# A change to a kernel

A Trainium2 kernel in raw Bass. Each change is traced through the code before it is run; then its result is given, and at the end why.

## The inputs

The reference program's inputs, by name, type and shape:

~~~text
L0_attn_x: float32 [2, 4096, 512]
L0_attn_Wq: float32 [512, 512]
L0_attn_Wk: float32 [512, 512]
L0_attn_Wv: float32 [512, 512]
L0_attn_Wa: float32 [512, 16]
L0_attn_ba: float32 [16]
L0_attn_Wb: float32 [512, 16]
L0_attn_bb: float32 [16]
L0_attn_Wg: float32 [512, 512]
L0_attn_Wo: float32 [512, 512]
L0_attn_g_norm: float32 [512]
L0_ffn_slot_init: float32 [64, 512]
L0_ffn_slot_scale: float32 [64, 1]
L0_ffn_w1: float32 [256, 1024]
L0_ffn_b1: float32 [256]
L0_ffn_w2: float32 [64, 256]
L0_ffn_b2: float32 [64]
L0_ffn_gru_wih: float32 [1536, 512]
L0_ffn_gru_whh: float32 [1536, 512]
L0_ffn_gru_bih: float32 [1536]
L0_ffn_gru_bhh: float32 [1536]
L0_ffn_wv: float32 [512, 512]
L0_ffn_bv: float32 [512]
L0_ffn_wo: float32 [512, 512]
L0_ffn_bo: float32 [512]
L0_ffn_tau: float32 [1]
~~~

## The kernel

This version passes the check below. Parts that the changes do not touch are left out, as marked.

~~~python
import numpy as np
import concourse.bass as bass
from concourse import mybir
from concourse.alu_op_type import AluOpType as ALU
from contextlib import ExitStack
f32 = mybir.dt.float32
i32 = mybir.dt.int32
ACT = mybir.ActivationFunctionType
AX = mybir.AxisListType
B, T, D = 2, 4096, 512
H, HD = 16, 32
NS, HID = 64, 256
P = 128
KC = D // P
NT = T // P
CH = 32
NC = P // CH
BIG = -3.0e38
def build(nc, x, Wq, Wk, Wv, Wa, ba, Wb, bb, Wg, Wo, g_norm, slot_init, slot_scale, w1, b1, w2, b2,
          wih, whh, bih, bhh, wv, bv, wo, bo, tau, out):
    ctx = ExitStack()
    with ctx:
# ... lines 23 to 36 left out
        WK = 4 * D + 2 * H
        W_K, W_Q, W_G, W_AB, W_V = 0, D, 2 * D, 3 * D, 3 * D + 2 * H
# ... lines 39 to 48 left out
        before = sb("before", P)
        upto = sb("upto", P)
        after = sb("after", P)
# ... lines 52 to 78 left out
        dm = [sb(f"dm{b}", H * (HD + 1)) for b in range(B)]
        E = [sb(f"E{b}", D) for b in range(B)]
        uw = [sb(f"uw{b}", 2 * D) for b in range(B)]
# ... lines 82 to 85 left out
        pk = [sb(f"pk{b}", 2 * D) for b in range(B)]
# ... lines 87 to 96 left out
        glx = sb("glx", NC * B * H)
# ... lines 98 to 100 left out
        def bc(col):
            return col.unsqueeze(2).to_broadcast([P, H, HD])
        def allheads(mask):
            return mask.unsqueeze(1).to_broadcast([P, H, HD])
        SMALL = {}
        at = 0
        for name, n in [("stats", 6), ("mv", 2), ("vs", 1), ("rstd", 1), ("nm", 1), ("nmr", 1),
# ... lines 108 to 110 left out
            SMALL[name] = (at, n)
            at += n
# ... lines 113 to 147 left out
        T = {name: sem2(name) for name in "gram_ps uw_ps nn pt qg uw ql".split()}
# ... lines 149 to 152 left out
        gq_turn, y1_turn = sem2("gq_turn"), sem2("y1_turn")
# ... lines 154 to 176 left out
        y_at = [banks(3, 2), banks(6, 2)]
# ... lines 178 to 182 left out
        gq_at = [[banks(6, 1), banks(5, 1)], [banks(2, 1), banks(5, 1)]]
# ... lines 184 to 218 left out
        wih_region = [(kqT[0], 2), (kqT[1], 2), (qg[0], 2), (qg[1], 2), (uw[0], 2), (uw[1], 2)]
# ... lines 220 to 241 left out
        wvn = [pk[k // 2][:, (k % 2) * D:(k % 2 + 1) * D] for k in range(KC)]
# ... lines 243 to 259 left out
        x2_mid = whole(kqT[0]) + whole(kqT[1]) + whole(qg[0]) + whole(qg[1]) + whole(uw[0]) + whole(uw[1])
# ... lines 261 to 263 left out
        at_all = [vk[0][:, 0:2 * D], vk[1][:, 0:2 * D], pk[0], pk[1]]
# ... lines 265 to 270 left out
        def mid(e, m):
            o_pe, o_act, o_dve = 9 * m, 8 * m, 9 * m
            if e is nc.tensor:
                mm, tr = nc.tensor.matmul, nc.tensor.transpose
                def turn(h):
# ... lines 276 to 278 left out
                def gate_product(dst, j, c, n):
                    for k in range(KC):
                        if j == 0 and k % 2 == 0:
                            e.wait_ge(mid_act, o_act + 1 + k // 2)
                        last = mm(dst, giT[:, k * P:(k + 1) * P], wihT_at(k, j)[:, c:c + n], start=(k == 0), stop=(k == KC - 1))
                    last.then_inc(mid_pe, 1)
                def value(k):
                    return mm(Bk[1][:, :], hTT[:, k * P:(k + 1) * P], voT_at(k), start=(k == 0), stop=(k == KC - 1))
                e.wait_ge(mid_dve, o_dve + 1)
                turn(0)
                e.wait_ge(mid_dve, o_dve + 2)
                turn(1)
# ... lines 291 to 298 left out
                turn(0)
# ... lines 300 to 302 left out
                turn(1)
# ... lines 304 to 324 left out
        def _(sp):
# ... lines 326 to 342 left out
            def load_rest(part):
                if part == 0:
                    for e in range(2):
                        load(pk[e][:, :].rearrange("p (k n) -> p k n", k=2),
# ... lines 347 to 359 left out
            def load_weights():
                wk = w_all[:, :].rearrange("p (k n) -> p k n", k=KC)
                for at, n, w in ((W_K, D, Wk), (W_V, D, Wv), (W_Q, D, Wq), (W_G, D, Wg), (W_AB, H, Wa), (W_AB + H, H, Wb)):
                    loadw(wk[:, :, at:at + n], w.rearrange("(k p) n -> p k n", p=P))
# ... lines 364 to 410 left out
            def since(sem_, value):
                if not isinstance(value, int) or value > 0:
                    sp.wait_ge(sem_, value)
# ... lines 414 to 466 left out
            def drain_loads():
                for b in range(B):
                    sp.wait_ge(y1_turn[b], 2 * NC * NT)
                for g in range(3):
                    at_load(g)
                for b in range(B):
                    sp.wait_ge(ch_ps[b], NC * NT)
# ... lines 474 to 629 left out
        def _(pe):
            mm, tr = nc.tensor.matmul, nc.tensor.transpose
# ... lines 632 to 650 left out
            def gh_part(r):
                pe.wait_ge(wt_ev, HSJ + 2 + r)
                for k in range(KC):
                    last = mm(gh_at, hsT[:, k * P:(k + 1) * P], whh_ring[r % 2][:, k * P:(k + 1) * P],
                              start=(k == 0), stop=(k == KC - 1))
                last.then_inc(gh_ps, 1)
            def value_part(k):
# ... lines 658 to 662 left out
                for e in range(KC):
                    last = mm(vo_at, wvn[e][:, k * P:(k + 1) * P], woT_at(e), start=(e == 0), stop=(e == KC - 1))
                last.then_inc(vo_ps, 1)
            def value_bias():
                pe.wait_ge(set_dve, 2)
                pe.wait_ge(vo_ev, KC)
                for e in range(KC):
                    last = mm(vo_at, bvx[:, e * P:(e + 1) * P], woT_at(e), start=(e == 0), stop=(e == KC - 1))
# ... lines 671 to 685 left out
            def route_hidden(n):
                for b in range(B):
                    pe.wait_ge(S["rxnT"], both(n, b))
                    for j2 in range(2):
                        for k in range(KC):
                            last = mm(ST[b][:, j2 * P:(j2 + 1) * P], w1T[:, k * HID + j2 * P:k * HID + (j2 + 1) * P],
                                      xnT[b][:, k * P:(k + 1) * P], start=(k == 0), stop=(k == KC - 1))
                    last.then_inc(S["h_ps"], 1)
            def route_logits(n):
                for b in range(B):
# ... lines 696 to 698 left out
                    for j2 in range(2):
                        last = mm(lgr_at[b], hT[b][:, j2 * P:(j2 + 1) * P], w2T[:, j2 * NS:(j2 + 1) * NS],
                                  start=(j2 == 0), stop=(j2 == 1))
                    last.then_inc(S["lg_ps"], 1)
            def route_slots(n):
                for b in range(B):
                    pe.wait_ge(S["al"], both(n, b))
                    mm(A[0][b * NS:(b + 1) * NS, :], alpha[:, b * NS:(b + 1) * NS], rx[n % 4][b][:, :],
                       start=(n == 1), stop=True, skip_group_check=True).then_inc(sl_ps, 1)
# ... lines 708 to 714 left out
            mm(A[0][:, :], aT_in[0:NS, :], hs[0:NS, :], start=True, stop=True).then_inc(set_pe, 1)
# ... lines 716 to 740 left out
            mm(Bk[1][:, 0:1], sums[:, :], ones[:, 0:1], start=True, stop=True).then_inc(last_sums, 1)
            mid(pe, 0)
            def q32(t, r, col, n):
                return t[CH * r:CH * (r + 1), col:col + n]
            def eight(t):
                return t.rearrange("p (h e) -> p h e", h=H // 2)
            def since(sem_, value):
                if not isinstance(value, int) or value > 0:
                    pe.wait_ge(sem_, value)
# ... lines 750 to 755 left out
            def ffn(n):
                pe.wait_ge(at_in, 16 * n)
                free((n - 2, (S["x2"], both(n - 2, 0))), (n - 1, (S["qn"], both(n - 1, 1))))
                free((n - 2, (T["uw"][1], nth(n - 2, 1))), (n - 1, (S["va"], both(n - 1, 1))))
                for b in range(B):
                    mm(ffn_at[b], aT_in[b * NS:(b + 1) * NS, :], sv[b * NS:(b + 1) * NS, :], start=True, stop=True)\
# ... lines 762 to 769 left out
            def project(b, at, n, dst, ks):
                for k in ks:
                    last = mm(dst, xnT[b][:, k * P:(k + 1) * P], w_all[:, k * WK + at:k * WK + at + n],
# ... lines 773 to 812 left out
            def proj_g(n, b, part):
# ... lines 814 to 819 left out
                for k in range(KC):
                    at = k * WK + W_G + part * P
                    last = mm(g_at[b][:, part * P:(part + 1) * P], w_all[:, at:at + P], xnT[b][:, k * P:(k + 1) * P],
# ... lines 823 to 825 left out
            def cum(n):
                pe.wait_ge(S["la"], n)
                free((n - 1, (T["uw"][1], nth(n - 1, 0))), (n, (S["kn"], both(n, 1))))
                for k, mask in enumerate((before, upto, after)):
                    mm(cum_at[:, 2 * k * H:2 * (k + 1) * H], mask[:, :], gla[:, :], start=(k == 0), stop=False, skip_group_check=True)
                for hq in range(NC):
                    last = mm(q32(cum_at, hq, 6 * H, 2 * H), ones[:, 0:HD], glx[:, hq * 2 * H:(hq + 1) * 2 * H],
                              start=False, stop=True, skip_group_check=True)
                last.then_inc(S["cum_ps"], 1)
            def dec(n, b):
# ... lines 836 to 840 left out
                mm(dec_at[b], after[:, :], dr[b][:, :], start=True, stop=True).then_inc(S["dec_ps"], 1)
            def gram(n, b, piece):
                part = piece // 2
                if piece == 0:
                    pe.wait_ge(S["kt"], both(n, b))
                    pe.wait_ge(S["qt"], both(n, b))
                    if b == 0:
                        free((n - 1, (T["uw"][0], nth(n - 1, 0))), (n, (S["kn"], both(n, 0))))
                    else:
                        free((n, (S["e4"], n)))
                if piece == 2:
                    if b == 0:
                        free((n - 2, (S["top"], both(n - 2 + NT, 1))), (n - 1, (T["qg"][0], nth(n - 1, 0))))
                    else:
                        free((n - 1, (S["ysq"], both(n - 1, 0))), (n, (S["va"], both(n, 0))))
                for h in range(piece * NC, (piece + 1) * NC):
                    at = (h - part * H // 2) * 2 * HD
                    for c in range(NC):
                        last = mm(q32(gram_at[b][part], c, at, 2 * HD), q32(kqT[b], c, h * 2 * HD, HD),
                                  q32(kqT[b], c, h * 2 * HD, 2 * HD), start=True, stop=True)
                if piece % 2 == 1:
                    last.then_inc(T["gram_ps"][b], 1)
            def apply_uw(n, b, piece):
                part = piece // 2
                if piece == 0:
                    pe.wait_ge(e_in[b], 16 * n)
                    pe.wait_ge(S["va"], both(n, b))
                    pe.wait_ge(S["vb"], both(n, b))
                    pe.wait_ge(S["kp"], both(n, b))
                    if b == 0:
                        free((n + 1, (S["kn"], both(n + 1, 0))), (n - 1, (S["yv"], both(n - 1, 1))))
                    else:
                        free((n + 1, (S["kn"], both(n + 1, 1))), (n - 1, (S["top"], both(n - 1 + NT, 0))))
                if piece == 2:
                    if b == 0:
                        free((n + 1, (S["va"], both(n + 1, 0))), (n - 1, (S["x2"], both(n - 1, 1))))
                    else:
                        free((n, (S["yv"], both(n, 0))))
                for h in range(piece * NC, (piece + 1) * NC):
                    at = (h - part * H // 2) * 2 * HD
                    for c in range(NC):
                        last = mm(q32(uw_at[b][part], c, at, 2 * HD), q32(E[b], c, h * HD, HD),
                                  vk3[b][CH * c:CH * (c + 1), n % 2::2 - n % 2, h, :], start=True, stop=True)
                if piece % 2 == 1:
                    last.then_inc(T["uw_ps"][b], 1)
            def qe_T(n, b, part):
                if part == 0:
                    pe.wait_ge(S["qe"], both(n, b))
                    if b == 0:
                        free((n - 1, (S["rxnT"], both(n - 1 + NT, 1))), (n, (T["pt"][0], nth(n, 1))))
                    else:
                        free((n + 1, (S["draw"], both(n + 1, 0))), (n, (S["gate"], both(n, 0))))
                else:
                    if b == 0:
                        free((n + 1, (S["xnT"], both(n + 1, 0))), (n - 1, (T["qg"][1], nth(n - 1, 1))))
                    else:
                        free((n + 1, (S["draw"], both(n + 1, 1))), (n, (T["qg"][0], nth(n, 1))))
                for k in range(2):
                    hb = 2 * part + k
# ... lines 900 to 907 stand in the diff
                    pe.wait_ge(S["kd"], both(n, b))
                    if part == 0:
                        if b == 0:
                            free((n, (T["uw"][0], nth(n, 1))))
                            free((n + 1, (S["va"], both(n + 1, 1))), (n - 1, (T["uw"][1], nth(n - 1, 1))))
                        else:
                            free((n + 1, (T["pt"][0], nth(n + 1, 1))), (n - 1, (S["top"], both(n - 1 + NT, 1))))
# ... lines 915 to 936 stand in the diff
                    pe.wait_ge(y1_turn[b], 2 * NC * n)
                since(scp[b], NC * (n - 1) + c)
                x = (c + 1) % 2
                for hb in range(KC):
                    for hq in range(NC):
                        at = (hb * NC + c) * 2 * HD
                        last = mm(q32(y_at[b], hq, at, 2 * HD), q32(st[b], hq, x * P + hb * HD, HD), q32(qg[b], hq, at, 2 * HD),
                                  start=False, stop=True, skip_group_check=True)
                last.then_inc(ch_ps[b], 1)
            def y_norm(n, b):
                pe.wait_ge(S["sqs"], both(n, b))
                if b == 0:
                    free((n, (S["ysq"], both(n, 0))))
                else:
                    free((n, (S["ysq"], both(n, 1))))
                mm(ones_at[b], sq[b][:, 0:P], ones[:, 0:1], start=True, stop=True).then_inc(S["ones_ps"], 1)
            def out_proj(n, b, part):
# ... lines 954 to 959 left out
                last = mm(wo_at[b], gate[b][:, part * P:(part + 1) * P], w_out[:, part * D:(part + 1) * D],
# ... lines 961 to 970 left out
            def hidden(n, b, part):
# ... lines 972 to 977 left out
                for k in range(KC):
                    last = mm(h_at[b][:, part * P:(part + 1) * P], w1T[:, k * HID + part * P:k * HID + (part + 1) * P],
# ... lines 980 to 982 left out
            def logits(n, b):
                pe.wait_ge(S["hT"], both(n + NT, b))
                if b == 1:
                    free((n + 1, (T["qg"][0], nth(n + 1, 0))), (n, (S["rxnT"], both(n + NT, 1))))
                for j2 in range(2):
                    last = mm(lg_at[b], hT2[b][:, j2 * P:(j2 + 1) * P], w2T[:, j2 * NS:(j2 + 1) * NS],
                              start=(j2 == 0), stop=(j2 == 1))
                last.then_inc(S["lg_ps"], 1)
            def slots(n):
                pe.wait_ge(S["al"], both(n + NT, 1))
                free((n + 2, (T["pt"][1], nth(n + 2, 0))), (n + 1, (T["uw"][1], nth(n + 1, 0))), (n, (S["top"], both(n + NT, 0))))
                for b in range(B):
                    mm(slot_at[b * NS:(b + 1) * NS, :], alpha[:, b * NS:(b + 1) * NS], rxn[b][:, :], start=True, stop=True).then_inc(S["slot_ps"], 1)
            def alpha_T(n):
                pe.wait_ge(S["al"], both(n + NT, 1))
# ... lines 998 to 1008 stand in the diff
                chain(NT - 3, 0, 0)
                dec(NT - 2, 0)
                gram(NT - 2, 0, 2)
                chain(NT - 3, 0, 1)
                apply_uw(NT - 3, 1, 1)
                qe_T(NT - 3, 1, 0)
                chain(NT - 3, 0, 2)
                cum(NT - 2)
                gram(NT - 2, 0, 3)
                chain(NT - 3, 0, 3)
                dec(NT - 2, 1)
                gram(NT - 2, 1, 0)
                gram(NT - 2, 1, 1)
                gram(NT - 2, 1, 2)
                gram(NT - 2, 1, 3)
                out_proj(NT - 3, 0, 0)
# ... lines 1025 to 1043 stand in the diff
                proj_vb(NT - 2, 1, 0)
                chain(NT - 3, 1, 2)
                proj_vb(NT - 2, 1, 1)
                proj_g(NT - 2, 0, 0)
                chain(NT - 3, 1, 3)
                proj_g(NT - 2, 0, 1)
                proj_g(NT - 2, 1, 0)
                out_proj(NT - 3, 1, 0)
                out_proj(NT - 3, 1, 1)
                out_proj(NT - 3, 1, 2)
                y_norm(NT - 3, 1)
                proj_g(NT - 2, 1, 1)
                out_proj(NT - 3, 1, 3)
                alpha_T(NT - 4)
# ... lines 1058 to 1071 left out
                qe_T(NT - 2, 0, 0)
# ... lines 1073 to 1077 left out
                qe_T(NT - 2, 0, 1)
                logits(NT - 3, 0)
# ... lines 1080 to 1105 left out
                logits(NT - 3, 1)
# ... lines 1107 to 1115 left out
                dec(NT - 1, 1)
                cum(NT - 1)
                chain(NT - 2, 0, 2)
                gram(NT - 1, 0, 3)
                chain(NT - 2, 0, 3)
                gram(NT - 1, 1, 0)
                gram(NT - 1, 1, 1)
                qe_T(NT - 2, 1, 0)
                out_proj(NT - 2, 0, 0)
                gram(NT - 1, 1, 2)
                out_proj(NT - 2, 0, 1)
                y_norm(NT - 2, 0)
                out_proj(NT - 2, 0, 2)
                gram(NT - 1, 1, 3)
# ... lines 1130 to 1145 stand in the diff
                chain(NT - 2, 1, 1)
                proj_g(NT - 1, 0, 1)
                chain(NT - 2, 1, 2)
                proj_g(NT - 1, 1, 0)
                proj_vb(NT - 1, 1, 0)
                proj_vb(NT - 1, 1, 1)
                chain(NT - 2, 1, 3)
                proj_g(NT - 1, 1, 1)
                first_xT(NT, 0)
                proj_g(NT - 1, 0, 2)
                proj_g(NT - 1, 0, 3)
                out_proj(NT - 2, 1, 0)
                y_norm(NT - 2, 1)
                last_xT(NT - 2, 0)
# ... lines 1160 to 1179 left out
                qe_T(NT - 1, 0, 0)
                qe_T(NT - 1, 0, 1)
                logits(NT - 2, 0)
# ... lines 1183 to 1189 left out
                proj_k(NT, 1, 1)
                proj_k(NT, 1, 2)
                proj_q(NT, 1, 0)
                proj_k(NT, 1, 3)
                proj_q(NT, 1, 1)
                apply_uw(NT - 1, 0, 0)
                apply_uw(NT - 1, 0, 1)
                apply_uw(NT - 1, 0, 2)
                apply_uw(NT - 1, 0, 3)
                proj_q(NT, 1, 2)
                apply_gy(NT - 1, 0, 0)
                apply_gy(NT - 1, 0, 1)
                apply_gy(NT - 1, 0, 2)
                apply_gy(NT - 1, 0, 3)
# ... lines 1204 to 1213 stand in the diff
                gram(NT, 0, 1)
                chain(NT - 1, 0, 1)
                chain(NT - 1, 0, 2)
                gram(NT, 0, 2)
                chain(NT - 1, 0, 3)
                apply_uw(NT - 1, 1, 1)
                dec(NT, 1)
                cum(NT)
                gram(NT, 0, 3)
                gram(NT, 1, 0)
                gram(NT, 1, 1)
                gram(NT, 1, 2)
                gram(NT, 1, 3)
                qe_T(NT - 1, 1, 0)
                out_proj(NT - 1, 0, 0)
                qe_T(NT - 1, 1, 1)
# ... lines 1230 to 1240 stand in the diff
                apply_gy(NT - 1, 1, 5)
                apply_gy(NT - 1, 1, 6)
                proj_g(NT, 0, 0)
                apply_gy(NT - 1, 1, 7)
                slots(NT - 2)
                proj_g(NT, 0, 1)
                proj_vb(NT, 1, 0)
                chain(NT - 1, 1, 0)
                proj_g(NT, 1, 0)
                proj_g(NT, 1, 1)
                chain(NT - 1, 1, 1)
                chain(NT - 1, 1, 2)
                proj_g(NT, 0, 2)
                proj_vb(NT, 1, 1)
# ... lines 1255 to 1264 left out
                y_norm(NT - 1, 1)
# ... lines 1266 to 1268 left out
                qe_T(NT, 0, 0)
# ... lines 1270 to 1275 left out
                qe_T(NT, 0, 1)
# ... lines 1277 to 1280 left out
                logits(NT - 1, 0)
                apply_gy(NT, 0, 4)
                apply_gy(NT, 0, 5)
                apply_gy(NT, 0, 6)
                apply_gy(NT, 0, 7)
                qe_T(NT, 1, 0)
                chain(NT, 0, 0)
                apply_uw(NT, 1, 0)
                chain(NT, 0, 1)
                logits(NT - 1, 1)
                chain(NT, 0, 2)
                chain(NT, 0, 3)
                apply_uw(NT, 1, 1)
# ... lines 1294 to 1306 stand in the diff
                apply_gy(NT, 1, 5)
                apply_gy(NT, 1, 6)
                apply_gy(NT, 1, 7)
                slots(NT - 1)
                chain(NT, 1, 0)
                chain(NT, 1, 1)
                chain(NT, 1, 2)
                chain(NT, 1, 3)
                alpha_T(NT - 1)
                out_proj(NT, 1, 0)
                out_proj(NT, 1, 1)
                last_xT(NT, 0)
                y_norm(NT, 1)
# ... lines 1320 to 1323 left out
                logits(NT, 0)
# ... lines 1325 to 1327 left out
                logits(NT, 1)
                slots(NT)
                alpha_T(NT)
            def first_pe():
# ... lines 1332 to 1385 left out
                qe_T(1, 0, 0)
# ... lines 1387 to 1399 left out
                qe_T(1, 0, 1)
# ... lines 1401 to 1421 left out
                qe_T(1, 1, 0)
                gram(2, 0, 1)
                gram(2, 0, 2)
                gram(2, 0, 3)
                chain(1, 0, 1)
                dec(2, 1)
                cum(2)
                chain(1, 0, 2)
                gram(2, 1, 0)
                chain(1, 0, 3)
                apply_gy(1, 1, 0)
                qe_T(1, 1, 1)
                out_proj(1, 0, 0)
                gram(2, 1, 1)
                gram(2, 1, 2)
                out_proj(1, 0, 1)
# ... lines 1438 to 1448 stand in the diff
                ffn(3)
                apply_gy(1, 1, 6)
                apply_gy(1, 1, 7)
                proj_g(2, 0, 0)
                chain(1, 1, 0)
                proj_g(2, 0, 1)
                chain(1, 1, 1)
                proj_g(2, 1, 0)
                proj_vb(2, 1, 0)
                chain(1, 1, 2)
                proj_g(2, 1, 1)
                chain(1, 1, 3)
                proj_g(2, 0, 2)
# ... lines 1462 to 1465 left out
                y_norm(1, 1)
# ... lines 1467 to 1479 left out
                qe_T(2, 0, 0)
# ... lines 1481 to 1486 left out
                logits(1, 0)
                proj_q(3, 0, 0)
                first_xT(3, 1)
                qe_T(2, 0, 1)
# ... lines 1491 to 1517 left out
                logits(1, 1)
# ... lines 1519 to 1533 left out
                y_norm(2, 0)
                qe_T(2, 1, 0)
# ... lines 1536 to 1541 left out
                qe_T(2, 1, 1)
# ... lines 1543 to 1550 left out
                slots(1)
# ... lines 1552 to 1566 left out
                y_norm(2, 1)
# ... lines 1568 to 1590 left out
                logits(2, 0)
                proj_va(4, 1, 0)
                proj_q(4, 0, 3)
                proj_va(4, 1, 1)
                hidden(2, 1, 1)
                proj_k(4, 1, 0)
                proj_q(4, 1, 0)
                qe_T(3, 0, 0)
                proj_k(4, 1, 1)
                proj_q(4, 1, 1)
                proj_k(4, 1, 2)
                proj_k(4, 1, 3)
                apply_uw(3, 0, 0)
                apply_uw(3, 0, 1)
                apply_uw(3, 0, 2)
# ... lines 1606 to 1624 stand in the diff
                chain(3, 0, 1)
                qe_T(3, 1, 0)
                chain(3, 0, 2)
                gram(4, 0, 2)
                chain(3, 0, 3)
                cum(4)
                dec(4, 1)
                gram(4, 0, 3)
                gram(4, 1, 0)
                out_proj(3, 0, 0)
                gram(4, 1, 1)
                out_proj(3, 0, 1)
                gram(4, 1, 2)
                gram(4, 1, 3)
                y_norm(3, 0)
                apply_gy(3, 1, 0)
# ... lines 1641 to 1650 stand in the diff
                apply_gy(3, 1, 6)
                apply_gy(3, 1, 7)
                slots(2)
                chain(3, 1, 0)
                proj_g(4, 0, 0)
                proj_g(4, 0, 1)
                ffn(5)
                chain(3, 1, 1)
                proj_vb(4, 1, 0)
                chain(3, 1, 2)
                chain(3, 1, 3)
                proj_g(4, 1, 0)
                proj_vb(4, 1, 1)
                last_xT(3, 0)
# ... lines 1665 to 1670 left out
                y_norm(3, 1)
# ... lines 1672 to 1689 left out
                qe_T(4, 0, 0)
                hidden(3, 1, 0)
                qe_T(4, 0, 1)
                logits(3, 0)
# ... lines 1694 to 1715 left out
            def step_pe(p, q, r, s):
# ... lines 1717 to 1726 left out
                if s is not None:
                    logits(s, 1)
# ... lines 1729 to 1738 left out
                    chain(r, 0, 3)
                if q is not None:
                    cum(q)
                    dec(q, 1)
                    gram(q, 0, 2)
                    gram(q, 0, 3)
                    gram(q, 1, 0)
                    gram(q, 1, 1)
                if r is not None:
                    qe_T(r, 1, 0)
                    y_norm(r, 0)
                    qe_T(r, 1, 1)
                if q is not None:
                    gram(q, 1, 2)
# ... lines 1753 to 1765 stand in the diff
                    apply_gy(r, 1, 5)
                    apply_gy(r, 1, 6)
                    apply_gy(r, 1, 7)
                if s is not None:
                    slots(s)
                if p is not None:
                    ffn(p)
                if r is not None:
                    chain(r, 1, 0)
                if q is not None:
                    proj_g(q, 0, 0)
                    proj_g(q, 0, 1)
                if r is not None:
                    chain(r, 1, 1)
# ... lines 1780 to 1796 left out
                if r is not None:
                    out_proj(r, 1, 0)
                    out_proj(r, 1, 1)
                    y_norm(r, 1)
# ... lines 1801 to 1819 left out
                if q is not None:
                    qe_T(q, 0, 0)
                    qe_T(q, 0, 1)
# ... lines 1823 to 1829 left out
                if r is not None:
                    logits(r, 0)
# ... lines 1832 to 1863 left out
            mm(lg_at[0][:, 0:1], sums[:, :], ones[:, 0:1], start=True, stop=True).then_inc(last_sums, 1)
            mid(pe, 1)
            for i in range(NT):
                if i % (NT // 4) == 0:
                    pe.wait_ge(at_x[i // (NT // 4)], 16)
                at = i % (NT // 4) * P
                for b in range(B):
                    if i >= 2:
                        pe.wait_ge(S["x1"], both(NT + i - 1, b))
                    mm(f2_bank[i % 2][b][:, :], at_all[i // (NT // 4)][b * NS:(b + 1) * NS, at:at + P], sv[b * NS:(b + 1) * NS, :],
                       start=True, stop=True).then_inc(S["ffn_ps"], 1)
        @block.scalar
        def _(sc):
# ... lines 1877 to 1927 left out
            def since(sem_, value):
                if not isinstance(value, int) or value > 0:
                    sc.wait_ge(sem_, value)
# ... lines 1931 to 1971 left out
            def y_mean(n, b):
                sc.wait_ge(S["ones_ps"], both(n, b))
                since(S["yrs"], both(n - 1, b))
                act(s(b, "yv"), ones_at[b], ACT.Identity, bias=eps[:, 0:1], scale=1.0 / D).then_inc(S["yv"], 1)
            def decay_exp(n):
                sc.wait_ge(S["cum_ps"], n)
                since(S["kp"], both(n - 1, 1))
                since(S["qe"], both(n - 1, 1))
                since(S["qaT"], both(n - 1, 1))
                since(S["kd"], both(n - 1, 1))
                act(e4, cum_at, ACT.Exp).then_inc(S["e4"], 1)
            def dec_exp(n, b):
                sc.wait_ge(S["dec_ps"], both(n, b))
# ... lines 1985 to 1994 stand in the diff
                    .then_inc(T["ql"][b], 1)
            def slot_copy(n):
                if n == NT:
                    return
                sc.wait_ge(S["slot_ps"], both(n, 1))
                since(S["sla"], n - 1)
                act(slt[:, :], slot_at, ACT.Copy).then_inc(S["slc"], 1)
            def y_square(n, b):
                sc.wait_ge(S["y3"], both(n, b))
                since(S["ones_ps"], both(n - 1, b))
                act(heads(sq[b]), heads(y_at[b], 2)[:, :, 0:HD], ACT.Square).then_inc(S["ysq"], 1)
            def last_normal(n, b):
                if n == NT and b == 0:
# ... lines 2008 to 2030 left out
            def last_act():
# ... lines 2032 to 2035 left out
                move_uw(NT - 3, 1, 0)
# ... lines 2037 to 2041 left out
                move_uw(NT - 3, 1, 1)
# ... lines 2043 to 2065 left out
                move_va(NT - 1, 0)
                gates_exp(NT - 1)
                key_square(NT - 1, 1)
                move_va(NT - 1, 1)
                move_uw(NT - 2, 0, 0)
                move_uw(NT - 2, 0, 1)
                gates_ln(NT - 1)
                move_gq(NT - 2, 0, 0)
                move_gq(NT - 2, 0, 1)
                query_square(NT - 1, 1)
                last_exp(NT - 3, 1)
                move_uw(NT - 2, 1, 0)
                dec_exp(NT - 1, 0)
                dec_exp(NT - 1, 1)
# ... lines 2080 to 2087 stand in the diff
                first_normal(NT, 0)
                move_vb(NT - 1, 1)
                y_square(NT - 2, 1)
                last_move(NT - 2, 0)
                y_mean(NT - 2, 1)
                move_xT(NT, 0)
                gate_of(NT - 1, 0)
                last_aT(NT - 3)
                gate_of(NT - 1, 1)
                last_normal(NT - 2, 1)
                last_gelu(NT - 2, 0)
                key_square(NT, 0)
                move_vb(NT, 0)
                last_move(NT - 2, 1)
# ... lines 2102 to 2109 left out
                move_uw(NT - 1, 0, 0)
                move_uw(NT - 1, 0, 1)
# ... lines 2112 to 2118 left out
                move_uw(NT - 1, 1, 0)
# ... lines 2120 to 2123 left out
                move_uw(NT - 1, 1, 1)
# ... lines 2125 to 2137 left out
                move_uw(NT, 0, 0)
                move_uw(NT, 0, 1)
# ... lines 2140 to 2143 left out
                move_uw(NT, 1, 0)
# ... lines 2145 to 2148 left out
                move_uw(NT, 1, 1)
# ... lines 2150 to 2165 left out
            def first_act():
# ... lines 2167 to 2196 left out
                move_uw(1, 0, 0)
                move_uw(1, 0, 1)
# ... lines 2199 to 2203 left out
                move_uw(1, 1, 0)
# ... lines 2205 to 2208 left out
                move_uw(1, 1, 1)
# ... lines 2210 to 2233 left out
                move_uw(2, 0, 0)
                key_square(3, 1)
                move_uw(2, 0, 1)
# ... lines 2237 to 2241 left out
                move_uw(2, 1, 0)
# ... lines 2243 to 2247 left out
                move_uw(2, 1, 1)
# ... lines 2249 to 2275 left out
                move_uw(3, 0, 0)
                move_uw(3, 0, 1)
# ... lines 2278 to 2282 left out
                move_uw(3, 1, 0)
# ... lines 2284 to 2288 left out
                move_uw(3, 1, 1)
# ... lines 2290 to 2311 left out
                move_uw(4, 0, 0)
                move_va(5, 1)
                last_gelu(3, 1)
                move_uw(4, 0, 1)
# ... lines 2316 to 2319 left out
            def step_act(p, q, r, s):
                if r is not None:
                    move_gq(r, 0, 0)
                    move_gq(r, 0, 1)
                if q is not None:
                    query_square(q, 1)
                if r is not None:
                    move_uw(r, 1, 0)
                if s is not None:
                    last_exp(s, 1)
                if q is not None:
                    dec_exp(q, 0)
                if r is not None:
                    y_square(r, 0)
                if q is not None:
                    decay_exp(q)
# ... lines 2336 to 2343 stand in the diff
                    slot_copy(s)
                if q is not None:
                    move_vb(q, 1)
                if p is not None:
                    first_normal(p, 0)
                if s is not None:
                    last_aT(s)
                if r is not None:
                    y_square(r, 1)
                if p is not None:
                    move_xT(p, 0)
                if r is not None:
                    y_mean(r, 1)
# ... lines 2357 to 2379 left out
                if q is not None:
                    move_uw(q, 0, 0)
                    move_uw(q, 0, 1)
# ... lines 2383 to 2398 left out
        def _(pl):
# ... lines 2400 to 2427 left out
            def since(sem_, value):
                if not isinstance(value, int) or value > 0:
                    pl.wait_ge(sem_, value)
# ... lines 2431 to 2455 left out
            def beta_mask(n, b):
# ... lines 2457 to 2459 left out
                own(g.tensor_tensor(D33[b][:, :, 1:HD + 1], allheads(tri[:, :]), bc(gbe[:, b * H:(b + 1) * H]), ALU.mult))
            def decay_mask(n, b):
                pl.wait_ge(S["draw"], both(n, b))
                g.tensor_tensor(D33[b][:, :, 1:HD + 1], heads(dr[b]), D33[b][:, :, 1:HD + 1], ALU.mult).then_inc(S["d33"], 1)
# ... lines 2464 to 2468 left out
            def key_written(n, b):
# ... lines 2470 to 2473 left out
                since(y1_turn[b], 2 * NC * (n - 1))
                g.tensor_tensor(heads(pk[b], 2)[:, :, HD:2 * HD], heads(kn[b]), bc(s(b, "bel")), ALU.mult).then_inc(S["kd"], 1)
# ... lines 2476 to 2481 left out
            def query_decayed(n, b):
                pl.wait_ge(S["e4"], n)
                pl.wait_ge(S["qn"], both(n, b))
                since(y1_turn[b], 2 * NC * (n - 1))
# ... lines 2486 to 2755 left out
        def _(ve):
# ... lines 2757 to 2818 left out
            def top_of(n, b, logits):
                lg, rep = lgt[b][:, 0:NS], lgt[b][:, NS:2 * NS]
                ve.wait_ge(S["lg_ps"], both(n, b))
                own(stt(lg, logits, itau[:, :], b2s[:, :], ALU.mult, ALU.add))
# ... lines 2823 to 2915 left out
            def since(sem_, value):
                if not isinstance(value, int) or value > 0:
                    ve.wait_ge(sem_, value)
# ... lines 2919 to 2943 left out
            def gates_decay(n):
# ... lines 2945 to 2948 left out
                tt(glx[:, :].rearrange("p (q x c) -> p q x c", q=NC, c=NC),
                   gla.rearrange("p (x q) -> p q x", q=NC).unsqueeze(3).to_broadcast([P, NC, B * KC, NC]),
                   chunk[:, 0:P:CH].unsqueeze(1).unsqueeze(1).to_broadcast([P, NC, B * KC, NC]), ALU.mult).then_inc(S["la"], 1)
# ... lines 2952 to 2973 left out
            def key_turn(n, b):
                since(T["gram_ps"][b], 2 * (n - 1))
                ve.wait_ge(S["kn"], both(n, b))
                v.transpose(heads(kqT[b], 2)[:, :, 0:HD], heads(kn[b])).then_inc(S["kt"], 1)
            def query_turn(n, b):
                since(T["gram_ps"][b], 2 * (n - 1))
                ve.wait_ge(S["qn"], both(n, b))
                v.transpose(heads(kqT[b], 2)[:, :, HD:2 * HD], heads(qs[b])).then_inc(S["qt"], 1)
            def some(part):
                return slice(part * H // 2, (part + 1) * H // 2)
            def eight(t):
                return t.rearrange("p (h e) -> p h e", h=H // 2)
            def coupling(n, b, part):
                ve.wait_ge(T["gram_ps"][b], nth(n, part))
                if part == 0:
                    ve.wait_ge(S["d33"], both(n, b))
                    since(n_out, 32 * (n - 1))
                stt(heads(nn[b])[:, some(part), :], eight(gram_at[b][part])[:, :, 0:HD], -1.0, D33[b][:, some(part), 0:HD],
# ... lines 2992 to 2998 stand in the diff
                if first == 1:
                    ve.wait_ge(n_in, 32 * n)
                    v.memset(yblk[:, 0:2 * D:CH + 1], 1.0)
                N = nblk.rearrange("p (s t) -> p s t", s=CH)
                Y = yblk.rearrange("p (r t) -> p r t", r=CH)
                for s_ in range(first, last):
                    rows, cols = s_, CH - 1 - s_
                    o = outer[:, 0:rows * cols].rearrange("p (r t) -> p r t", r=rows)
                    own(tt(o, Y[:, 0:rows, s_:s_ + 1].to_broadcast([P, rows, cols]),
                           N[:, s_:s_ + 1, s_ + 1:CH].to_broadcast([P, rows, cols]), ALU.mult))
                    ins = tt(Y[:, 0:rows, s_ + 1:CH], Y[:, 0:rows, s_ + 1:CH], o, ALU.add)
                    if s_ < CH - 2:
                        own(ins)
                    else:
                        ins.then_inc(inv, 1)
            def chunk_kept(n, b, part):
                ve.wait_ge(T["ql"][b], nth(n, part))
                if part == 0:
                    ve.wait_ge(S["qaT"], both(n, b))
                    since(ch_ps[b], NC * (n - 1))
                tt(heads(qg[b], 2)[:, some(part), HD:2 * HD], eight(gq_at[b][part])[:, :, HD:2 * HD],
                   heads(qa[b][:, D:2 * D])[:, some(part), :], ALU.add).then_inc(T["qg"][b], 1)
            def state(n, b, c):
                ve.wait_ge(ch_ps[b], NC * (n - 1) + c + 1)
                new = y_at[b].rearrange("p (k c e) -> p k c e", k=KC, c=NC)[:, :, c, HD:2 * HD]
                v.transpose(st[b][:, (c % 2) * P:(c % 2 + 1) * P].rearrange("p (k e) -> p k e", k=KC), new).then_inc(scp[b], 1)
            def gated(n, b):
                ve.wait_ge(ch_ps[b], NC * n)
                ve.wait_ge(S["gate"], both(n, b))
                tt(heads(gate[b]), heads(y_at[b], 2)[:, :, 0:HD], heads(gate[b]), ALU.mult).then_inc(S["y3"], 1)
# ... lines 3029 to 3597 left out
~~~

## The check

Each version is built for the chip and then run in the instruction-level simulator with its race detector on. The run must end, and the outputs must be finite and agree with the reference within bounds. A version can fail by a data race, a semaphore race, a deadlock, NaN or inf, wrong values, a read of memory that it has not written, or a refusal by the build. The simulator fills memory that was never written with NaN and refuses most reads of bytes that still belong to an earlier tile. The race detector takes semaphore waits and drains, with what follows from them, as order. Queue order serves between TensorE's matmuls and transposes, except in the row-tile case below; on another engine it does not order a compute instruction's write after an earlier compute instruction's read, whatever the distance. It also counts as data races, when nothing orders them, two engines on one PSUM bank and 32-partition quadrant, reads included; two matmuls from different row tiles of one tiling mode into one bank and quadrant; and two Pool instructions in which different Q7 cores both read or both write the same 16 partitions, the cores being counted from each operand's start partition. A wait on an engine's compute instruction covers its earlier compute instructions. Most reads of SBUF or PSUM bytes last written under another tensor's name are refused, padding included.

## Change 1, to the kernel above

~~~diff
--- before.py
+++ after.py
@@ -900,8 +900,8 @@
                     mm(eight(gq_at[b][part])[:, k * NC:(k + 1) * NC, 0:HD], qa[b][:, hb * P:(hb + 1) * P],
                        ident[:, :].rearrange("p (c e) -> p c e", c=NC), start=(k == 0), stop=False, skip_group_check=True)
             def apply_gy(n, b, piece):
-                part, r = piece // NC, piece % NC
-                turn = 2 * NC * (n - 1) + piece
+                part, r = piece % 2, piece // 2
+                turn = 2 * NC * (n - 1) + piece - 1
                 if r == 0:
                     pe.wait_ge(T["uw"][b], nth(n, part))
                     pe.wait_ge(T["pt"][b], nth(n, part))
@@ -915,22 +915,20 @@
                             free((n + 1, (T["pt"][0], nth(n + 1, 0))), (n, (T["uw"][0], nth(n, 0))))
                 else:
                     pe.wait_ge(gq_turn[b], turn)
-                for k in range(2):
-                    for c in range(NC):
-                        hq = (c + r) % NC
-                        at = ((2 * part + k) * NC + hq) * 2 * HD
-                        last = mm(q32(gq_at[b][part], hq, (k * NC + c) * 2 * HD, 2 * HD), q32(uw[b], c, at + HD, HD),
-                                  q32(pk[b], c, at, 2 * HD), start=False, stop=True, skip_group_check=True)
-                last.then_inc(gq_turn[b], 1)
-                if r > 0:
                     pe.wait_ge(y1_turn[b], turn)
                 for k in range(2):
                     for c in range(NC):
                         hq = (c + r) % NC
                         at = ((2 * part + k) * NC + hq) * 2 * HD
-                        last = mm(q32(y_at[b], hq, ((2 * part + k) * NC + c) * 2 * HD, 2 * HD), q32(uw[b], c, at, HD),
-                                  q32(pk[b], c, at, 2 * HD), start=(k == 0 and r == 0), stop=False, skip_group_check=True)
-                last.then_inc(y1_turn[b], 1)
+                        gq = mm(q32(gq_at[b][part], hq, (k * NC + c) * 2 * HD, 2 * HD), q32(uw[b], c, at + HD, HD),
+                                q32(pk[b], c, at, 2 * HD), start=False, stop=True, skip_group_check=True)
+                    for c in range(NC):
+                        hq = (c + r + 2) % NC
+                        at = ((2 * part + k) * NC + hq) * 2 * HD
+                        y1 = mm(q32(y_at[b], hq, ((2 * part + k) * NC + c) * 2 * HD, 2 * HD), q32(uw[b], c, at, HD),
+                                q32(pk[b], c, at, 2 * HD), start=(k == 0 and r == 0), stop=False, skip_group_check=True)
+                gq.then_inc(gq_turn[b], 1)
+                y1.then_inc(y1_turn[b], 1)
             def chain(n, b, c):
                 if c == 0:
                     pe.wait_ge(T["qg"][b], 2 * n)
@@ -998,11 +996,11 @@
                 free((n + 2, (S["vb"], both(n + 2, 1))), (n, (S["slc"], n)))
                 tr(aT_at, alpha[:, :], ident[:, :]).then_inc(aT_ps, 1)
             def last_pe():
-                gram(NT - 2, 0, 0)
-                logits(NT - 4, 1)
                 proj_q(NT - 2, 1, 2)
                 apply_gy(NT - 3, 0, 6)
                 apply_gy(NT - 3, 0, 7)
+                gram(NT - 2, 0, 0)
+                logits(NT - 4, 1)
                 proj_q(NT - 2, 1, 3)
                 apply_uw(NT - 3, 1, 0)
                 gram(NT - 2, 0, 1)
@@ -1025,19 +1023,19 @@
                 out_proj(NT - 3, 0, 1)
                 apply_gy(NT - 3, 1, 0)
                 y_norm(NT - 3, 0)
+                apply_uw(NT - 3, 1, 2)
+                apply_uw(NT - 3, 1, 3)
+                qe_T(NT - 3, 1, 1)
                 apply_gy(NT - 3, 1, 1)
                 out_proj(NT - 3, 0, 2)
-                apply_uw(NT - 3, 1, 2)
                 out_proj(NT - 3, 0, 3)
                 apply_gy(NT - 3, 1, 2)
-                apply_uw(NT - 3, 1, 3)
                 apply_gy(NT - 3, 1, 3)
-                qe_T(NT - 3, 1, 1)
                 apply_gy(NT - 3, 1, 4)
-                slots(NT - 4)
                 apply_gy(NT - 3, 1, 5)
                 apply_gy(NT - 3, 1, 6)
                 apply_gy(NT - 3, 1, 7)
+                slots(NT - 4)
                 ffn(NT - 1)
                 chain(NT - 3, 1, 0)
                 chain(NT - 3, 1, 1)
@@ -1130,16 +1128,16 @@
                 apply_gy(NT - 2, 1, 0)
                 apply_uw(NT - 2, 1, 2)
                 out_proj(NT - 2, 0, 3)
+                apply_uw(NT - 2, 1, 3)
+                qe_T(NT - 2, 1, 1)
                 apply_gy(NT - 2, 1, 1)
                 apply_gy(NT - 2, 1, 2)
-                qe_T(NT - 2, 1, 1)
                 apply_gy(NT - 2, 1, 3)
-                apply_uw(NT - 2, 1, 3)
-                slots(NT - 3)
                 apply_gy(NT - 2, 1, 4)
                 apply_gy(NT - 2, 1, 5)
                 apply_gy(NT - 2, 1, 6)
                 apply_gy(NT - 2, 1, 7)
+                slots(NT - 3)
                 ffn(NT)
                 chain(NT - 2, 1, 0)
                 proj_g(NT - 1, 0, 0)
@@ -1204,10 +1202,10 @@
                 proj_q(NT, 1, 3)
                 apply_gy(NT - 1, 0, 4)
                 apply_gy(NT - 1, 0, 5)
-                gram(NT, 0, 0)
                 apply_gy(NT - 1, 0, 6)
                 dec(NT, 0)
                 apply_gy(NT - 1, 0, 7)
+                gram(NT, 0, 0)
                 logits(NT - 2, 1)
                 apply_uw(NT - 1, 1, 0)
                 chain(NT - 1, 0, 0)
@@ -1230,11 +1228,11 @@
                 y_norm(NT - 1, 0)
                 out_proj(NT - 1, 0, 1)
                 apply_gy(NT - 1, 1, 0)
+                apply_uw(NT - 1, 1, 2)
+                apply_uw(NT - 1, 1, 3)
                 apply_gy(NT - 1, 1, 1)
                 out_proj(NT - 1, 0, 2)
-                apply_uw(NT - 1, 1, 2)
                 out_proj(NT - 1, 0, 3)
-                apply_uw(NT - 1, 1, 3)
                 apply_gy(NT - 1, 1, 2)
                 apply_gy(NT - 1, 1, 3)
                 apply_gy(NT - 1, 1, 4)
@@ -1294,13 +1292,13 @@
                 qe_T(NT, 1, 1)
                 out_proj(NT, 0, 0)
                 apply_gy(NT, 1, 0)
+                apply_uw(NT, 1, 2)
+                apply_uw(NT, 1, 3)
                 apply_gy(NT, 1, 1)
                 out_proj(NT, 0, 1)
                 apply_gy(NT, 1, 2)
                 y_norm(NT, 0)
                 out_proj(NT, 0, 2)
-                apply_uw(NT, 1, 2)
-                apply_uw(NT, 1, 3)
                 apply_gy(NT, 1, 3)
                 out_proj(NT, 0, 3)
                 apply_gy(NT, 1, 4)
@@ -1438,11 +1436,11 @@
                 out_proj(1, 0, 2)
                 y_norm(1, 0)
                 gram(2, 1, 3)
+                apply_uw(1, 1, 2)
+                apply_uw(1, 1, 3)
                 apply_gy(1, 1, 1)
                 out_proj(1, 0, 3)
                 apply_gy(1, 1, 2)
-                apply_uw(1, 1, 2)
-                apply_uw(1, 1, 3)
                 apply_gy(1, 1, 3)
                 apply_gy(1, 1, 4)
                 apply_gy(1, 1, 5)
@@ -1606,19 +1604,19 @@
                 apply_uw(3, 0, 3)
                 proj_q(4, 1, 2)
                 apply_gy(3, 0, 0)
+                qe_T(3, 0, 1)
                 apply_gy(3, 0, 1)
                 apply_gy(3, 0, 2)
-                qe_T(3, 0, 1)
                 apply_gy(3, 0, 3)
                 apply_gy(3, 0, 4)
                 proj_q(4, 1, 3)
-                logits(2, 1)
                 apply_gy(3, 0, 5)
                 apply_uw(3, 1, 0)
                 apply_uw(3, 1, 1)
                 dec(4, 0)
                 apply_gy(3, 0, 6)
                 apply_gy(3, 0, 7)
+                logits(2, 1)
                 gram(4, 0, 0)
                 gram(4, 0, 1)
                 chain(3, 0, 0)
@@ -1641,10 +1639,10 @@
                 out_proj(3, 0, 2)
                 qe_T(3, 1, 1)
                 apply_uw(3, 1, 2)
+                apply_uw(3, 1, 3)
                 apply_gy(3, 1, 1)
                 out_proj(3, 0, 3)
                 apply_gy(3, 1, 2)
-                apply_uw(3, 1, 3)
                 apply_gy(3, 1, 3)
                 apply_gy(3, 1, 4)
                 apply_gy(3, 1, 5)
@@ -1753,13 +1751,13 @@
                     gram(q, 1, 3)
                 if r is not None:
                     apply_gy(r, 1, 0)
+                    apply_uw(r, 1, 2)
+                    apply_uw(r, 1, 3)
                     apply_gy(r, 1, 1)
                     out_proj(r, 0, 0)
                     out_proj(r, 0, 1)
                     apply_gy(r, 1, 2)
                     apply_gy(r, 1, 3)
-                    apply_uw(r, 1, 2)
-                    apply_uw(r, 1, 3)
                     out_proj(r, 0, 2)
                     out_proj(r, 0, 3)
                     apply_gy(r, 1, 4)
@@ -1985,10 +1983,10 @@
                 act(dr[b][:, :], dec_at[b], ACT.Exp).then_inc(S["draw"], 1)
             def move_uw(n, b, part):
                 sc.wait_ge(T["uw_ps"][b], nth(n, part))
-                since(y1_turn[b], 2 * NC * (n - 2) + NC * (part + 1))
+                since(y1_turn[b], 2 * NC * (n - 2) + 2 * NC - 1 + part)
                 act(uw[b][:, part * D:(part + 1) * D], uw_at[b][part], ACT.Copy).then_inc(T["uw"][b], 1)
             def move_gq(n, b, part):
-                sc.wait_ge(gq_turn[b], 2 * NC * (n - 1) + NC * (part + 1))
+                sc.wait_ge(gq_turn[b], 2 * NC * (n - 1) + 2 * NC - 1 + part)
                 since(ch_ps[b], NC * (n - 1))
                 rows = slice(part * H // 2, (part + 1) * H // 2)
                 act(heads(qg[b], 2)[:, rows, 0:HD], gq_at[b][part].rearrange("p (h e) -> p h e", h=H // 2)[:, :, 0:HD], ACT.Copy)\
@@ -2080,8 +2078,8 @@
                 decay_exp(NT - 1)
                 y_square(NT - 2, 0)
                 y_mean(NT - 2, 0)
+                move_uw(NT - 2, 1, 1)
                 move_gq(NT - 2, 1, 0)
-                move_uw(NT - 2, 1, 1)
                 last_normal(NT - 2, 0)
                 move_gq(NT - 2, 1, 1)
                 slot_copy(NT - 3)
@@ -2336,8 +2334,8 @@
                     dec_exp(q, 1)
                 if r is not None:
                     y_mean(r, 0)
+                    move_uw(r, 1, 1)
                     move_gq(r, 1, 0)
-                    move_uw(r, 1, 1)
                     move_gq(r, 1, 1)
                     last_normal(r, 0)
                 if s is not None:
@@ -2992,7 +2990,7 @@
                     ALU.mult, ALU.mult).then_inc(T["nn"][b], 1)
             def reading(n, b, part):
                 ve.wait_ge(T["gram_ps"][b], nth(n, part))
-                since(y1_turn[b], 2 * NC * (n - 2) + NC * (part + 1))
+                since(y1_turn[b], 2 * NC * (n - 2) + 2 * NC - 1 + part)
                 tt(heads(pk[b], 2)[:, some(part), 0:HD], eight(gram_at[b][part])[:, :, HD:2 * HD], D33[b][:, some(part), 1:HD + 1], ALU.mult)\
                     .then_inc(T["pt"][b], 1)
             def invert(n, first, last):
~~~

### Trace

1. The diff, hunk by hunk:
 - `apply_gy`: `part, r = piece % 2, piece // 2`, and `turn` drops by one. The gq and y1 matmuls are interleaved, with y1 using `hq = (c + r + 2) % NC`. Touches `gq_at`, `y_at`, `gq_turn`, `y1_turn`.
 - `last_pe`, tile NT-3: `gram(NT - 2, 0, 0)` and `logits(NT - 4, 1)` go after `apply_gy(NT - 3, 0, 7)`. `apply_uw` pieces 2 and 3 and `qe_T(.., 1, 1)` go before `apply_gy(.., 1, 1)`, and `slots` moves later.
 - `last_pe`, NT-2: `apply_uw(.., 1, 3)` and `qe_T` move earlier, `slots` later.
 - `last_pe`, NT-1: `gram(NT, 0, 0)` moves later; `apply_uw` 2 and 3 move earlier.
 - `last_pe`, NT: `apply_uw(NT, 1, 2)` and `(NT, 1, 3)` move up between `apply_gy(NT, 1, 0)` and `(NT, 1, 1)`.
 - `first_pe`, tiles 1 and 3, and `step_pe`: similar moves. At tile 3 `qe_T(3, 0, 1)` moves earlier and `logits(2, 1)` later.
 - `move_uw`, `move_gq`, `reading`: thresholds become `2 * NC - 1 + part`.
 - `last_act` and `step_act`: `move_uw(.., 1, 1)` goes before `move_gq(.., 1, 0)`.

2. Turn counts. Take b=0, n=1, base 0. Pieces 0 and 1 are r=0 of parts 0 and 1. Piece 2 (part 0, r=1) waits for both turns to reach 1, so piece 0 is complete. Piece 3 waits for 2, so piece 1 is complete. Piece 7 waits for 6, so piece 5 is complete. Each wait covers the previous r of the same part. Two adjacent pieces can overlap, but their parts lie in different banks: `gq_at[0]` is banks 6 and 5, and `gq_at[1]` is 2 and 5. `y_at[0]` is banks 3 and 4, and `y_at[1]` is 6 and 7. A part spans 8 × 64 = 512 fp32 columns, one bank of y. This closes the row-tile question between pieces.

3. Row tiles within a piece. With r=0, gq sends c=0..3 to quadrants 0..3 and y1 sends them to 2,3,0,1. Within either bank each quadrant gets one row tile, the same for k=0 and k=1. With r=3, gq gives 3,0,1,2 and y1 gives 1,2,3,0, again a permutation. No two row tiles meet in one bank and quadrant.

4. Are values and `has_written` bits kept? Over r=0..3 the y1 pairs (c, hq) cover all 16, only in rotated order. `at` is computed again from the new `hq`, so source and destination heads agree. `start=(k == 0 and r == 0)` gives one start per quadrant and bank, issued before the k=1 writes of that quadrant. The Trainium skill states that a first matmul clears the bits over its bank and written quadrants, so later columns overwrite. Each part has its own bank, so piece 1's starts leave part 0 alone. This closes.

5. Increments. `gq` and `y1` hold the k=1, c=3 matmuls, each the last of its kind. The Trainium skill's TensorE page has matmuls complete in program order, so each increment covers its piece. Part 0 ends with piece 6 (count 7) and part 1 with piece 7 (count 8). `2 * NC - 1 + part` gives 7 and 8. `chain` at c=0 still waits for `2 * NC * n`. The thresholds agree.

6. Piece 1 now needs `T["uw"][b]` at `nth(n, 1)` and a prior `qe_T(n, b, 1)`. At b=1: NT-3 has uw 2, uw 3, `qe_T`, then piece 1; NT-2 the same; NT-1 has `qe_T(NT - 1, 1, 1)` earlier and uw 2, 3 before piece 1. Tiles 1 and 3 and `step_pe` also have both before piece 1. On the scalar queue, `move_gq(.., 1, 0)` needs piece 6, behind piece 1, so `move_uw(.., 1, 1)` must come first; the two printed swaps do that. The scalar order at the other tiles is left out.

7. What does the earlier `apply_uw(.., 1, 2)` itself wait for? Its lines for b=1, piece 2 are `else: free((n, (S["yv"], both(n, 0))))`. `yv` is raised only by `y_mean(n, b)`, which starts with `sc.wait_ge(S["ones_ps"], both(n, b))`, and `ones_ps` is raised by `y_norm(n, b)` on the tensor queue. So `y_norm(n, 0)` has to precede `apply_uw(n, 1, 2)` on that queue.

8. Site by site. NT-3: `y_norm(NT - 3, 0)` directly precedes uw 2. NT-2: `y_norm(NT - 2, 0)` stands before `out_proj(NT - 2, 0, 2)`, well ahead. NT-1: `y_norm(NT - 1, 0)` stands ahead of `apply_gy(NT - 1, 1, 0)`. Tile 1: `y_norm(1, 0)` precedes `gram(2, 1, 3)` and then uw 2. Tile 3 and `step_pe`: `y_norm` comes earlier. All of these hold.

9. Tile NT. The new order is `apply_gy(NT, 1, 0)`, `apply_uw(NT, 1, 2)`, `apply_uw(NT, 1, 3)`, `apply_gy(NT, 1, 1)`, `out_proj(NT, 0, 1)`, `apply_gy(NT, 1, 2)`, `y_norm(NT, 0)`. Here `y_norm` follows uw 2. Before the change it stood above both `apply_uw` lines. With NT = 32, `both(32, 0)` as the b=0 entry needs `y_mean(32, 0)`, which needs `ones_ps` from `y_norm(32, 0)`, queued behind the waiting matmul.

10. Could `free` skip that wait? Its body is left out. The tagged pairs `(n + 1, ..), (n - 1, ..)` fit a choice by tile number in 1..NT; with n = NT the only pair carries tile NT, which is in range. `y_norm` itself uses the same form, `free((n, (S["ysq"], both(n, 0))))`. Could another increment fill `yv`? The only printed one is in `y_mean`, and an earlier tile's count is short of the value for (NT, 0). Nothing printed opens the cycle.

11. Remaining moves: `logits(n, 1)` frees on `T["qg"][0]` at `nth(n + 1, 0)`, hence needs piece 6 of b=0; the moved `logits` calls all follow piece 7. `gram(NT, 0, 0)` moves only behind pieces 6 and 7 of b=0. The `logits` call in `step_pe` relative to its b=0 pieces is left out. No further fault is visible.

12. Weighing: the new piece arithmetic, banks and thresholds hold up. The certain-looking fault is the tensor queue in tile NT: uw piece 2 waits on `yv` of (NT, 0), whose producer chain begins at a `y_norm` behind it. It is independent of timing. The forecast is a deadlock near the end, the remaining doubt being the unseen body of `free`.

Verdict before the run: it deadlocks (chance of passing: 13 in 100).

### Result

The version deadlocked.

~~~text
DeadlockException: Deadlock detected!
simulate(): machine quiescent with 41 timeline(s) still parked — deadlock:
  Core 0: ACT waits for PE, PE waits for ACT.
  Core 0: ACT is stuck at I-37168 (EventSemaphore, just before kernel.py:1973): ones_ps (Sem137) is 62 and must be
~~~

## Trying a fix

Step 9 found this fault. The message shows ACT parked before the `act` of `y_mean`, with `ones_ps` at 62, two increments for each of 31 tiles. The required value is cut off; it is likely 63, for (NT, 0). The repair must queue `y_norm(NT, 0)` before `apply_uw(NT, 1, 2)`.

~~~diff
--- before.py
+++ after.py
@@ -1293,4 +1293,5 @@
                 out_proj(NT, 0, 0)
                 apply_gy(NT, 1, 0)
+                y_norm(NT, 0)
                 apply_uw(NT, 1, 2)
                 apply_uw(NT, 1, 3)
@@ -1298,5 +1299,4 @@
                 out_proj(NT, 0, 1)
                 apply_gy(NT, 1, 2)
-                y_norm(NT, 0)
                 out_proj(NT, 0, 2)
                 apply_gy(NT, 1, 3)
~~~

`y_norm(NT, 0)` no longer sits behind the product that needs its result, so `ones_ps` can rise, then `yv`, then piece 2 can run. It moves ahead only of pieces 1 and 2 and one `out_proj`; tile NT-1 already has that order. The remaining risk is the left-out scalar order: `move_gq(NT, 1, 0)` before `move_uw(NT, 1, 1)` would deadlock next. A race hidden by the stop is also possible. Chance of passing: 83 in 100.

The patched version passed the check.

The pass confirms the order in tile NT and shows that neither feared risk, a further deadlock or a hidden race, arises in the simulator; the patched version was not run on a chip. The patch cures the fault and keeps the whole change. "It moves ahead only of pieces 1 and 2 and one `out_proj`" is false: it also passes both `apply_uw` calls. Those calls now queue behind the `y_norm` waits. Moving them below `y_norm` together with pieces 1 and 2, in the same order, is the other place; with piece 2 left above piece 1, the wait of piece 3 would count piece 2 in place of piece 1.

## Why change 1 failed

The deciding rule comes from the code's waits and queue order: on an in-order queue, the call that starts a chain must stand ahead of the wait for the chain's result. Before the change `y_norm(NT, 0)` stood above both `apply_uw` lines, and that protected them. A chip would hang too, since no event can raise the semaphore (not run).

The trace in hindsight. The forecast was right. Steps 7 and 9 decided it, and both hold. Step 8's six other sites recount correctly. Step 11 is slightly wrong where it says that `gram(NT, 0, 0)` moves only behind pieces 6 and 7: the diff also takes it past `dec(NT, 0)`, which did no harm, since the patched version keeps that order and passes. Step 10 rested on the left-out body of `free`; the deadlock and the pass after moving `y_norm` fit a wait there, though the PE instruction is not named. The pass also agrees with steps 2 to 6: the new pieces, banks and thresholds are kept and bring no race or refusal. The scalar order left open in step 6 and the `step_pe` position of `logits` left open in step 11 brought no stop. The trace named no second fault, and none showed.

To carry over. When calls on an in-order queue are reordered, follow each wait inside a call that now stands earlier, relative to others, back through the other engines to the call that starts its chain, and check at every unrolled copy of the schedule that this call still stands ahead.
